# A change to a kernel

A Trainium2 kernel in Tile for eight cores. Each change is traced through the code before it is run; then its result is given, and at the end why.

## The inputs

From the reference program:

~~~python
kernel_name = 'mk_conv_seq_d2_conv_nchw512_r2_0c22c0'
~~~

The reference program's inputs, by name, type and shape, before any split over the cores:

~~~text
x: bfloat16 [4, 256, 32, 32]
L0_conv_Wb: bfloat16 [256, 256]
L0_conv_Wc: bfloat16 [256, 256]
L0_conv_Wd: bfloat16 [256, 256]
L0_conv_gamma: bfloat16 [1]
L1_conv_gamma: bfloat16 [256]
L1_conv_beta: bfloat16 [256]
L1_conv_wq: bfloat16 [256, 256]
L1_conv_bq: bfloat16 [256]
L1_conv_wk: bfloat16 [256, 256]
L1_conv_bk: bfloat16 [256]
L1_conv_wv: bfloat16 [256, 256]
L1_conv_bv: bfloat16 [256]
L1_conv_wp: bfloat16 [256, 256]
L1_conv_bp: bfloat16 [256]
~~~

## The kernel

This version passes the check below.

~~~python
import contextlib
from concourse import bass, mybir
from concourse.libnrt import (
    PhysicalAddress,
    get_dma_mask_from_physical,
    logical_to_physical_core_id,
)
BF = mybir.dt.bfloat16
F32 = mybir.dt.float32
I32 = mybir.dt.int32
ACT = mybir.ActivationFunctionType
ALU = mybir.AluOpType
AX = mybir.AxisListType
ET = mybir.EngineType
P = 128
GROUPS = [list(range(8))]
CHUNKS = [(0, 256), (256, 128), (384, 128)]
NORM2_MAX = 480.0
RECIP_MIN, RECIP_MAX = 1e-30, 1e24
def input_shard_spec():
    return {"x": (("core_a", "core_b"), None, None, None)}
def _phys(arm, rank):
    lg = arm.logical - arm.logical % 8 + rank
    return logical_to_physical_core_id(lg, arm.node_id_4)
def _route(arm, rank):
    ph = _phys(arm, rank)
    pa = PhysicalAddress.from_phys(ph, node_id=arm.node_id_4)
    mask = get_dma_mask_from_physical(arm.pa.phys, pa.phys)
    return dict(pid=pa.pnc, routing_id=pa.rid, dma_engine_mask=mask)
def _incs(arm, ranks):
    return sum(
        bin(get_dma_mask_from_physical(_phys(arm, r), arm.pa.phys)).count("1")
        for r in ranks
    )
def kernel(tc, ins, outs):
    nc = tc.nc
    x, out = ins["x"], outs[0]
    pe, act, dve, pool = nc.tensor, nc.scalar, nc.vector, nc.gpsimd
    Exp = ACT.Exp
    xv = x[0].rearrange("(t p) h w -> p t (h w)", p=P)
    ov = out[:, :, :, :].rearrange("b (t p) h w -> b p t (h w)", p=P)
    with contextlib.ExitStack() as es:
        cst = es.enter_context(tc.tile_pool(name="cst", bufs=1))
        big = es.enter_context(tc.tile_pool(name="big", bufs=1))
        wk = es.enter_context(tc.tile_pool(name="wk", bufs=2))
        sm = es.enter_context(tc.tile_pool(name="sm", bufs=4))
        psb = es.enter_context(
            tc.tile_pool(name="psb", bufs=2, space=bass.MemoryType.PSUM)
        )
        psm = es.enter_context(
            tc.tile_pool(name="psm", bufs=4, space=bass.MemoryType.PSUM)
        )
        def mm(*a, **k):
            k.setdefault("skip_group_check", True)
            return pe.matmul(*a, **k)
        st_p = cst.tile([P, 4], F32, name="st_p")
        kp = big.tile([P, 2, 512], BF, name="kp")
        vp = big.tile([P, 4, 4, 65], BF, name="vp")
        fl8 = cst.tile([1, 8, 1], F32, name="fl8")
        gats = [
            [big.tile([P, 2, 2, 2, w], BF, name="gat%d%d" % (c, sd)) for sd in range(2)]
            for c, (n0, w) in enumerate(CHUNKS)
        ]
        fx1p = big.tile([P, 2, 512], BF, name="fx1p")
        fgat = big.tile([P, 8, 1024], BF, name="fgat")
        def wload(name, eng):
            t = big.tile([P, 2, 256], BF, name="n_" + name)
            eng.dma_start(
                out=t[:], in_=ins[name][:, :].rearrange("(t p) c -> p t c", p=P)
            )
            return t
        wb = wload("L0_conv_Wb", act)
        wc = wload("L0_conv_Wc", act)
        xs = big.tile([P, 2, 1024], BF, name="xs")
        act.dma_start(out=xs[:, :, 0:512], in_=xv[:, :, 0:512])
        act.preload_act_table_set("natural_log_exp_and_others")
        half = nc.sync.partition_id() % 2
        xq = big.tile([P, 2, 512], BF, name="xq")
        def qload(c):
            n0, w = CHUNKS[c]
            at = nc.sync.snap(half * w + 2 * n0)
            nc.sync.dma_start(out=xq[:, :, n0 : n0 + w], in_=xv[:, :, bass.ds(at, w)])
        qload(0)
        wd = wload("L0_conv_Wd", nc.sync)
        nc.sync.dma_start(out=xs[:, :, 512:1024], in_=xv[:, :, 512:1024])
        for c in range(1, len(CHUNKS)):
            qload(c)
        wq = wload("L1_conv_wq", nc.sync)
        wkk = wload("L1_conv_wk", nc.sync)
        wv = wload("L1_conv_wv", nc.sync)
        wp = wload("L1_conv_wp", nc.sync)
        with contextlib.ExitStack() as es2:
            cc = es2.enter_context(
                tc.collective(
                    replica_groups=GROUPS,
                    shared_outs=[st_p[:], kp[:], vp[:], fl8[:], fx1p[:], fgat[:]]
                    + [g[:] for gg in gats for g in gg],
                    sems=8 + 2 * len(CHUNKS),
                )
            )
            es2.enter_context(
                tc.manual_schedule(engines={ET.PE, ET.Activation, ET.DVE, ET.Pool})
            )
            s_st, s_k0, s_k1, s_v0, s_v1, s_fl, s_f0, s_f1 = cc.sems[:8]
            s_g = cc.sems[8:]
            wz = cst.tile([P, 512], BF, name="wz")
            dve.memset(wz[:], 0.0)
            avg = cst.tile([P, P], F32, name="avg")
            dve.memset(avg[:], 1.0 / P)
            ident = cst.tile([P, P], BF, name="ident")
            pool.memset(ident[:], 1.0)
            pool.affine_select(
                out=ident[:], in_=ident[:], compare_op=ALU.is_equal, fill=0.0, base=0,
                pattern=[[-1, P]], channel_multiplier=1,
            )
            g0b = cst.tile([P, 1], BF, name="g0b")
            pool.dma_start(
                out=g0b[:], in_=ins["L0_conv_gamma"][:].partition_broadcast(P)
            )
            dT = big.tile([P, 8, 257], BF, name="dT")
            pool.memset(dT[:, :, 256:257], 1.0)
            grp = cst.tile([P, 16, 8], F32, name="grp")
            pool.memset(grp[:], 1.0 / 8192)
            pool.affine_select(
                out=grp[:], in_=grp[:], compare_op=ALU.is_ge, fill=0.0, base=0,
                pattern=[[-8, 16], [0, 8]], channel_multiplier=1,
            )
            pool.affine_select(
                out=grp[:], in_=grp[:], compare_op=ALU.is_ge, fill=0.0, base=7,
                pattern=[[8, 16], [0, 8]], channel_multiplier=-1,
            )
            vrow = cst.tile([12, P], BF, name="vrow")
            for i, n in enumerate(["gamma", "beta", "bq", "bk", "bv", "bp"]):
                pool.dma_start(
                    out=vrow[2 * i : 2 * i + 2, :],
                    in_=ins["L1_conv_" + n][:].rearrange("(t p) -> t p", p=P),
                )
            ind = cst.tile([P, 2, 1], BF, name="ind")
            pool.memset(ind[:], 0.0)
            pool.memset(ind[0:64, 0:1, :], 1.0)
            pool.memset(ind[64:128, 1:2, :], 1.0)
            eps = cst.tile([P, 1], F32, name="eps")
            pool.memset(eps[:], 1e-5)
            ones = cst.tile([P, 1], F32, name="ones")
            pool.memset(ones[:], 1.0)
            v = big.tile([P, 4, 4, 65], BF, name="v")
            pool.memset(v[:, :, :, 64:65], 1.0)
            def spin(n):
                wps = psm.tile([P, 512], F32, name="wps", tag="m")
                for i in range(n):
                    mm(wps[:], wz[:, 0:P], wz[:], start=True, stop=True)
            spin(6)
            def copy(eng, o, i):
                (act.copy if eng is act else dve.tensor_copy)(out=o, in_=i)
            def wtrans(w, name, eng):
                ps = psm.tile([P, 2, 256], BF, name="ps_wt", tag="m")
                for ot in range(2):
                    for ct in range(2):
                        pe.transpose(
                            ps[:, ct, ot * P : (ot + 1) * P],
                            w[:, ot, ct * P : (ct + 1) * P],
                            ident[:],
                        )
                t = big.tile([P, 2, 256], BF, name="t_" + name)
                if eng is None:
                    return t, ps
                copy(eng, t[:], ps[:])
                return t
            a_sb = big.tile([P, 2, 256], BF, name="a_sb")
            for ct in range(2):
                aps = psm.tile([P, 256], F32, name="aps", tag="m")
                for ot in range(2):
                    mm(
                        aps[:], wb[:, ot, ct * P : (ct + 1) * P], wc[:, ot, :],
                        start=(ot == 0), stop=(ot == 1),
                    )
                copy((dve, act)[ct], a_sb[:, ct, :], aps[:])
            z = big.tile([P, 2, 512], BF, name="z")
            def Z(hf, ea, eb):
                n = slice(256 * hf, 256 * hf + 256)
                for mt in range(2):
                    zp = psm.tile([P, 256], F32, name="zp", tag="m")
                    for ct in range(2):
                        mm(
                            zp[:], a_sb[:, ct, mt * P : (mt + 1) * P], xq[:, ct, n],
                            start=(ct == 0), stop=(ct == 1),
                        )
                    copy((ea, eb)[mt], z[:, mt, n], zp[:])
            g0 = cst.tile([P, 1], F32, name="g0")
            dps = psm.tile([P, 2, 256], BF, name="dps", tag="m")
            wdT = big.tile([P, 2, 256], BF, name="wdT")
            def WDT():
                for ot in range(2):
                    for ct in range(2):
                        pe.transpose(
                            dps[:, ct, ot * P : (ot + 1) * P],
                            wd[:, ot, ct * P : (ct + 1) * P], ident[:],
                        )
                dve.tensor_copy(out=g0[:], in_=g0b[:])
                dve.tensor_scalar(
                    out=wdT[:], in0=dps[:], scalar1=g0[:], scalar2=None, op0=ALU.mult
                )
            def DT(jp, eng):
                dp = psm.tile([P, 2, 256], F32, name="dp", tag="m")
                for jj in range(2):
                    j = 2 * jp + jj
                    for ct in range(2):
                        mm(
                            dp[:, jj, :], xs[:, ct, j * P : (j + 1) * P], wdT[:, ct, :],
                            start=(ct == 0), stop=(ct == 1),
                        )
                copy(eng, dT[:, 2 * jp : 2 * jp + 2, 0:256], dp[:])
            x1 = big.tile([P, 2, 512], BF, name="x1")
            junk = big.tile([P, 2, P], BF, name="junk")
            sta = cst.tile([P, 4, 4], F32, name="sta")
            shift = cst.tile([P, 1], F32, name="shift")
            rs4 = cst.tile([P, 4], F32, name="rs4")
            ex, accL, ats, xas = {}, {}, {}, {}
            def SHIFT():
                sp = psm.tile([P, P], F32, name="sh", tag="m")
                for ct in range(2):
                    mm(sp[:], xs[:, ct, 0:P], z[:, ct, 0:P], start=(ct == 0), stop=(ct == 1))
                nmx = cst.tile([P, 1], F32, name="nmx0")
                dve.reduce_max(out=nmx[:], in_=sp[:], axis=AX.X, negate=True)
                return nmx
            def SHIFT2(nmx):
                sp = psm.tile([P, 1], F32, name="sh2", tag="m")
                mm(sp[:], avg[:], nmx[:], start=True, stop=True)
                dve.tensor_copy(out=shift[:], in_=sp[:])
            def L0S(s, mid=None):
                hf, m0 = s // 2, 4 * (s % 2)
                sp = psb.tile([P, 4, 256], F32, name="sp", tag="b")
                for jj in range(4):
                    j = m0 + jj
                    for ct in range(2):
                        mm(
                            sp[:, jj, :], xs[:, ct, j * P : (j + 1) * P],
                            z[:, ct, 256 * hf : 256 * hf + 256],
                            start=(ct == 0), stop=(ct == 1),
                        )
                    if mid and jj == 1:
                        mid()
                e = ex[s] = wk.tile([P, 4, 256], BF, name="ex")
                act.activation(out=e[:], in_=sp[:], func=Exp, bias=shift[:])
            def L0PV(s):
                hf, m0 = s // 2, 4 * (s % 2)
                for ii in range(2):
                    i = 2 * hf + ii
                    if m0 == 0:
                        accL[i] = psm.tile([P, 257], F32, name="accL", tag="m")
                    for jj in range(4):
                        mm(
                            accL[i][:], ex[s][:, jj, ii * P : (ii + 1) * P],
                            dT[:, m0 + jj, :], start=(m0 + jj == 0), stop=(m0 + jj == 7),
                        )
            def L0N(i, eng):
                dve.reciprocal(out=rs4[:, i : i + 1], in_=accL[i][:, 256:257])
                at = ats[i] = wk.tile([P, 256], BF, name="at")
                if eng is act:
                    act.activation(
                        out=at[:], in_=accL[i][:, 0:256], func=ACT.Copy,
                        scale=rs4[:, i : i + 1],
                    )
                else:
                    dve.tensor_scalar(
                        out=at[:], in0=accL[i][:, 0:256], scalar1=rs4[:, i : i + 1],
                        scalar2=None, op0=ALU.mult,
                    )
            def L0X(i, pl, tag):
                n = slice(i * P, (i + 1) * P)
                xas[i] = []
                for ct in range(2):
                    xa = pl.tile([P, P], F32, name="xa", tag=tag)
                    mm(xa[:], ident[:], xq[:, ct, n], start=True, stop=False)
                    xas[i].append(xa)
            def L0A(i):
                n = slice(i * P, (i + 1) * P)
                xa = xas[i]
                for ct in range(2):
                    mm(
                        xa[ct][:], ats[i][:, ct * P : (ct + 1) * P], ident[:],
                        start=False, stop=True,
                    )
                for ct in range(2):
                    dve.tensor_scalar(
                        out=x1[:, ct, n], in0=xa[ct][:], scalar1=1.0, scalar2=0.0,
                        op0=ALU.mult, op1=ALU.add, accum_out=sta[:, ct, i : i + 1],
                    )
                    act.activation(
                        out=junk[:, 1 - ct, :], in_=xa[1 - ct][:], func=ACT.Square,
                        accum_out=sta[:, 3 - ct, i : i + 1],
                    )
            Z(0, dve, act)
            WDT()
            nmx = SHIFT()
            L0S(0, lambda: SHIFT2(nmx))
            DT(0, dve)
            Z(1, act, act)
            L0S(1)
            DT(1, dve)
            DT(2, dve)
            DT(3, dve)
            L0PV(0)
            L0S(2)
            L0PV(1)
            L0N(0, dve)
            L0N(1, dve)
            L0S(3)
            L0X(0, psm, "m")
            L0A(0)
            L0X(1, psm, "m")
            L0A(1)
            L0PV(2)
            wqT = wtrans(wq, "wq", dve)
            L0PV(3)
            L0N(2, act)
            L0N(3, dve)
            spin(2)
            L0X(2, psb, "b")
            L0X(3, psm, "m")
            L0A(2)
            L0A(3)
            st_o = cst.tile([P, 4], F32, name="st_o")
            dve.tensor_reduce(out=st_o[:], in_=sta[:], axis=AX.X, op=ALU.add)
            def send_peer(dst, src, sem):
                for arm in tc.SwitchCoreId([ET.Pool], n=256):
                    cc.remote_dma(
                        dst, src, remote_sem=sem, **_route(arm, (arm.logical % 8) ^ 1)
                    )
            send_peer(st_p[:], st_o[:], s_st)
            vps = psm.tile([P, 12], BF, name="vps", tag="m")
            pe.transpose(vps[:], vrow[:], ident[:12, :12])
            vec = cst.tile([P, 6, 2], F32, name="vec")
            dve.tensor_copy(out=vec[:].rearrange("p a b -> p (a b)"), in_=vps[:])
            vecb = cst.tile([P, 6, 2], BF, name="vecb")
            dve.tensor_copy(out=vecb[:].rearrange("p a b -> p (a b)"), in_=vps[:])
            GA, BE, BQ, BK, BV, BP = range(6)
            wkT = wtrans(wkk, "wk", act)
            wvT = wtrans(wv, "wv", act)
            xg = big.tile([P, 2, 512], BF, name="xg")
            for ct in range(2):
                dve.tensor_scalar(
                    out=xg[:, ct, :], in0=x1[:, ct, :], scalar1=vec[:, GA, ct : ct + 1],
                    scalar2=None, op0=ALU.mult,
                )
            gps = psm.tile([P, 4], F32, name="gps", tag="m")
            grp2 = grp[:].rearrange("p a b -> p (a b)")
            mm(gps[:], grp2, st_o[:], start=True, stop=False)
            spin(2)
            cc.wait_inc(s_st, 16, acquire=[st_p[:]])
            mm(gps[:], grp2, st_p[:], start=False, stop=True)
            nvar = cst.tile([P, 2], F32, name="nvar")
            gmean = cst.tile([P, 2], F32, name="gmean")
            dve.tensor_copy(out=gmean[:], in_=gps[:, 0:2])
            for ct in range(2):
                dve.scalar_tensor_tensor(
                    out=nvar[:, ct : ct + 1], in0=gmean[:, ct : ct + 1],
                    scalar=gmean[:, ct : ct + 1], in1=gps[:, 2 + ct : 3 + ct],
                    op0=ALU.mult, op1=ALU.subtract,
                )
            mg = cst.tile([P, 2], F32, name="mg")
            dve.tensor_tensor(out=mg[:], in0=gmean[:], in1=vec[:, GA, :], op=ALU.mult)
            lnv = cst.tile([P, 2], F32, name="lnv")
            act.activation(out=lnv[:], in_=nvar[:], func=ACT.Ln, bias=eps[:], scale=-1.0)
            rstd = cst.tile([P, 2], F32, name="rstd")
            act.activation(out=rstd[:], in_=lnv[:], func=Exp, scale=-0.5)
            bps = psm.tile([P, 4, 2], F32, name="bps", tag="m")
            bias = cst.tile([P, 4, 2], F32, name="bias")
            for s, w in ((0, wqT), (1, wkT), (2, wvT)):
                for ot in range(2):
                    for ct in range(2):
                        mm(
                            bps[:, s, ot : ot + 1], w[:, ct, ot * P : (ot + 1) * P],
                            vecb[:, BE, ct : ct + 1],
                            start=(s == 0 and ot == 0 and ct == 0), stop=True,
                        )
            dve.tensor_tensor(
                out=bias[:, 0:3, :], in0=bps[:, 0:3, :], in1=vec[:, BQ : BV + 1, :], op=ALU.add
            )
            bvb = cst.tile([P, 2], BF, name="bvb")
            dve.tensor_copy(out=bvb[:], in_=bias[:, 2, :])
            spin(4)
            hn = big.tile([P, 2, 512], BF, name="hn")
            for hf in range(2):
                n = slice(256 * hf, 256 * hf + 256)
                for ct in range(2):
                    dve.tensor_scalar(
                        out=hn[:, ct, n], in0=xg[:, ct, n], scalar1=mg[:, ct : ct + 1],
                        scalar2=rstd[:, ct : ct + 1], op0=ALU.subtract, op1=ALU.mult,
                    )
            q = big.tile([P, 2, 512], BF, name="q")
            k = big.tile([P, 2, 512], BF, name="k")
            def proj(dst, w, b, hp, eng, lo=0, hi=512):
                pq = psm.tile([P, 512], F32, name="pq", tag="m")
                for ct in range(2):
                    mm(
                        pq[:, lo:hi], w[:, ct, hp * P : (hp + 1) * P], hn[:, ct, lo:hi],
                        start=(ct == 0), stop=(ct == 1),
                    )
                bb = bias[:, b, hp : hp + 1]
                if eng is act:
                    act.activation(
                        out=dst[:, hp, lo:hi], in_=pq[:, lo:hi], func=ACT.Identity, bias=bb
                    )
                else:
                    dve.tensor_scalar(
                        out=dst[:, hp, lo:hi], in0=pq[:, lo:hi], scalar1=bb, scalar2=None,
                        op0=ALU.add,
                    )
            def vproj(jp):
                pv = psm.tile([P, 2, 256], F32, name="pv", tag="m")
                for jj in range(2):
                    j = 2 * jp + jj
                    for ct in range(2):
                        mm(
                            pv[:, jj, :], hn[:, ct, j * P : (j + 1) * P], wvT[:, ct, :],
                            start=(ct == 0), stop=(ct == 1),
                        )
                dve.tensor_copy(
                    out=v[:, 2 * jp : 2 * jp + 2, :, 0:64],
                    in_=pv[:].rearrange("p a (h d) -> p a h d", h=4),
                )
            NC = len(CHUNKS)
            steps = []
            for c, (n0, w) in enumerate(CHUNKS):
                order = [(0, 0), (1, 0), (0, 1), (1, 1)]
                if c == NC - 1:
                    order = [(0, 0), (0, 1), (1, 0), (1, 1)]
                for hp, side in order:
                    nj = 512 // w
                    for j0 in range(0, 4, nj):
                        steps.append((c, hp, side, j0, nj))
            ids = [(c, hp if c == NC - 1 else 0) for c, hp, _, _, _ in steps]
            pts = {}
            def S(t):
                c, hp, side, j0, nj = steps[t]
                n0, w = CHUNKS[c]
                sp = psb.tile([P, 2, nj, w], F32, name="sp2", tag="b")
                ks = (k, kp)[side]
                for jj in range(nj):
                    j = j0 + jj
                    for h in range(2):
                        mm(
                            sp[:, h, jj, :],
                            ks[64 * h : 64 * h + 64, hp, j * P : (j + 1) * P],
                            q[64 * h : 64 * h + 64, hp, n0 : n0 + w],
                            start=True, stop=True,
                        )
                pt = pts[t] = wk.tile([P, 2, nj, w], BF, name="pt", tag="pt", bufs=4)
                act.activation(out=pt[:], in_=sp[:], func=Exp, scale=0.125)
            accs = {}
            def PV(t):
                c, hp, side, j0, nj = steps[t]
                n0, w = CHUNKS[c]
                g = ids[t][1]
                first = ids.index(ids[t]) == t
                last = t + 1 == len(steps) or ids[t + 1] != ids[t]
                split = c == NC - 1
                if first:
                    for i in range(w // P):
                        accs[c, g, i] = psm.tile(
                            [P, 2 if split else 4, 65], F32, name="acc", tag="m"
                        )
                vs = (v, vp)[side]
                for i in range(w // P):
                    for jj in range(nj):
                        for h in range(2):
                            mm(
                                accs[c, g, i][:, h if split else 2 * hp + h, :],
                                pts[t][:, h, jj, i * P : (i + 1) * P],
                                vs[:, j0 + jj, 2 * hp + h, :],
                                start=(first and jj == 0 and h == 0),
                                stop=(last and jj == nj - 1 and h == 1),
                            )
            at2s, ans = {}, {}
            def NORM(c, g, i):
                acc = accs[c, g, i]
                nh = 2 if c == NC - 1 else 4
                rc = sm.tile([P, nh, 1], F32, name="rc%d" % nh)
                dve.reciprocal(out=rc[:], in_=acc[:, :, 64:65])
                an = ans[c, g, i] = wk.tile([P, nh, 64], BF, name="an%d" % nh)
                dve.tensor_tensor(
                    out=an[:], in0=acc[:, :, 0:64],
                    in1=rc[:].to_broadcast([P, nh, 64]), op=ALU.mult,
                )
            def TR(c, g, i):
                an = ans[c, g, i][:].rearrange("p h d -> p (h d)")
                nt_ = 1 if c == NC - 1 else 2
                tp2 = psm.tile([P, nt_, P], BF, name="tp2", tag="m")
                for ct in range(nt_):
                    pe.transpose(tp2[:, ct, :], an[:, ct * P : (ct + 1) * P], ident[:])
                if (c, g) not in at2s:
                    at2s[c, g] = wk.tile([P, nt_, CHUNKS[c][1]], BF, name="at2_%d" % nt_)
                dve.tensor_copy(out=at2s[c, g][:, :, i * P : (i + 1) * P], in_=tp2[:])
            def rsc(c):
                return gats[c][0][:, 0, :, 0, :]
            def PROJ(c):
                n0, w = CHUNKS[c]
                pr = psm.tile([P, 2, w], F32, name="pr", tag="m")
                for ot in range(2):
                    for ct in range(2):
                        mm(
                            pr[:, ot, :], wpT[:, ct, ot * P : (ot + 1) * P],
                            at2s[c, 0][:, ct, :], start=(ct == 0), stop=(ct == 1),
                        )
                for ot in range(2):
                    dve.scalar_tensor_tensor(
                        out=rsc(c)[:, ot, :], in0=pr[:, ot, :], scalar=bias[:, 3, ot : ot + 1],
                        in1=x1[:, ot, n0 : n0 + w], op0=ALU.add, op1=ALU.add,
                    )
            prl = {}
            def PROJL(part):
                c = NC - 1
                n0, w = CHUNKS[c]
                if part == 0:
                    prl[0] = psb.tile([P, 2, 512], F32, name="prl", tag="b")
                    for ot in range(2):
                        mm(
                            prl[0][:, ot, 0:w], ident[:], x1[:, ot, n0 : n0 + w],
                            start=True, stop=False,
                        )
                for ot in range(2):
                    mm(
                        prl[0][:, ot, 0:w], wpT[:, part, ot * P : (ot + 1) * P],
                        at2s[c, part][:, 0, :], start=False, stop=(part == 1),
                    )
                if part == 1:
                    act.activation(
                        out=rsc(c)[:, 0, :], in_=prl[0][:, 0, 0:w], func=ACT.Identity,
                        bias=bias[:, 3, 0:1],
                    )
                    dve.tensor_scalar(
                        out=rsc(c)[:, 1, :], in0=prl[0][:, 1, 0:w], scalar1=bias[:, 3, 1:2],
                        scalar2=None, op0=ALU.add,
                    )
            def SEND(c, sa, sb):
                n0, w = CHUNKS[c]
                lastc = c == NC - 1
                engs = [ET.Pool, ET.SP] + ([ET.Activation] if lastc else [])
                for arm in tc.SwitchCoreId(engs, n=256):
                    rank = arm.logical % 8
                    if rank:
                        for t in range(2):
                            cc.remote_dma(
                                gats[c][rank // 4][:, rank // 2 % 2, t, rank % 2, :],
                                rsc(c)[:, t, :],
                                remote_sem=(sa, sb)[rank // 4], **_route(arm, 0),
                            )
                    else:
                        for sd, sem in ((0, sa), (1, sb)):
                            g = gats[c][sd]
                            eng = act if (lastc and sd == 0) else nc.sync
                            cc.wait_inc(
                                sem, 2 * _incs(arm, range(4 * sd + 1 - sd, 4 * sd + 4)),
                                acquire=[g[:]] if sd else [g[:, 0, :, 1, :], g[:, 1]],
                            )
                            for b in range(2):
                                eng.dma_start(
                                    out=ov[2 * sd + b][:, :, 2 * n0 : 2 * (n0 + w)],
                                    in_=g[:, b].rearrange("p t g n -> p t (g n)"),
                                )
            def check_scores():
                nps = psm.tile([P, 16, 2], F32, name="nps", tag="m")
                for a in range(2):
                    for hp in range(2):
                        for i in range(4):
                            mm(
                                nps[:, 8 * a + 4 * hp + i, :],
                                sq[:, a, hp, i * P : (i + 1) * P],
                                ind[:].rearrange("p a b -> p (a b)"),
                                start=(a == 0 and hp == 0 and i == 0), stop=True,
                            )
                okt = cst.tile([P, 32], F32, name="okt")
                cnt = cst.tile([P, 2], F32, name="cnt")
                dve.tensor_scalar(
                    out=okt[:], in0=nps[:].rearrange("p a b -> p (a b)"),
                    scalar1=NORM2_MAX, scalar2=0.0, op0=ALU.is_le, op1=ALU.add,
                    accum_out=cnt[:, 0:1],
                )
                cl = cst.tile([P, 4], F32, name="cl")
                dve.tensor_scalar(
                    out=cl[:], in0=rs4[:], scalar1=RECIP_MIN, scalar2=RECIP_MAX,
                    op0=ALU.max, op1=ALU.min,
                )
                ok4 = cst.tile([P, 4], F32, name="ok4")
                dve.scalar_tensor_tensor(
                    out=ok4[:], in0=cl[:], scalar=1.0, in1=rs4[:],
                    op0=ALU.mult, op1=ALU.is_equal, accum_out=cnt[:, 1:2],
                )
                return cnt
            proj(q, wqT, 0, 0, dve, 0, 256)
            proj(k, wkT, 1, 0, act, 0, 256)
            proj(k, wkT, 1, 0, dve, 256, 512)
            send_peer(kp[:, 0, :], k[:, 0, :], s_k0)
            S(0)
            proj(q, wqT, 0, 1, dve, 0, 256)
            S(1)
            proj(k, wkT, 1, 1, dve)
            send_peer(kp[:, 1, :], k[:, 1, :], s_k1)
            vproj(0)
            S(2)
            vproj(1)
            wpT = wtrans(wp, "wp", dve)
            send_peer(
                vp[:].rearrange("p a h d -> p (a h d)"),
                v[:].rearrange("p a h d -> p (a h d)"), s_v0,
            )
            S(3)
            PV(0)
            for ot in range(2):
                for ct in range(2):
                    mm(
                        bps[:, 3, ot : ot + 1], wpT[:, ct, ot * P : (ot + 1) * P],
                        bvb[:, ct : ct + 1], start=(ot == 0 and ct == 0), stop=True,
                    )
            dve.tensor_tensor(
                out=bias[:, 3, :], in0=bps[:, 3, :], in1=vec[:, BP, :], op=ALU.add
            )
            cc.wait_inc(s_k0, 16, acquire=[kp[:, 0, :]])
            cc.wait_inc(s_k1, 16, acquire=[kp[:, 1, :]])
            cc.wait_inc(s_v0, 16, acquire=[vp[:]])
            PV(1)
            nt = len(steps)
            todo = []
            for t in range(2, nt):
                if t + 2 < nt:
                    S(t + 2)
                PV(t)
                if t == 2:
                    proj(q, wqT, 0, 0, dve, 256, 512)
                    proj(q, wqT, 0, 1, dve, 256, 512)
                if t == 3:
                    sq = big.tile([P, 2, 2, 512], BF, name="sq")
                    for a, s in ((0, q), (1, k)):
                        dve.tensor_tensor(out=sq[:, a], in0=s[:], in1=s[:], op=ALU.mult)
                if todo:
                    todo.pop(0)()
                if t == 5:
                    cnt = check_scores()
                if t == 6:
                    cps = psm.tile([1, 1], F32, name="cps", tag="m")
                    mm(cps[:], cnt[:, 0:1], ones[:], start=True, stop=False)
                    mm(cps[:], cnt[:, 1:2], ones[:], start=False, stop=True)
                    fl = cst.tile([1, 1], F32, name="fl")
                    dve.tensor_copy(out=fl[:], in_=cps[:])
                    cc.remote_dma_broadcast_einops(
                        fl8[:], fl[:], remote_sem=s_fl, repeat="R p f -> S p R f"
                    )
                c, g = ids[t]
                if t + 1 == nt or ids[t + 1] != ids[t]:
                    n_i = CHUNKS[c][1] // P
                    for i in range(n_i):
                        NORM(c, g, i)
                    todo.append(lambda c=c, g=g, n_i=n_i: [TR(c, g, i) for i in range(n_i)])
                    if c < NC - 1:
                        def fin(c=c):
                            PROJ(c)
                            SEND(c, s_g[2 * c], s_g[2 * c + 1])
                        todo.append(fin)
            while len(todo) > 1:
                todo.pop(0)()
            PROJL(0)
            todo.pop(0)()
            PROJL(1)
            SEND(NC - 1, s_g[2 * NC - 2], s_g[2 * NC - 1])
            cc.wait_inc(s_fl, 16, acquire=[fl8[:]])
            tot = cst.tile([1, 1], F32, name="tot")
            dve.tensor_reduce(
                out=tot[:], in_=fl8[:].rearrange("p a b -> p (a b)"), axis=AX.X, op=ALU.add
            )
            bad = cst.tile([1, 1], I32, name="bad")
            dve.tensor_scalar(
                out=bad[:], in0=tot[:], scalar1=float(8 * P * 36), scalar2=None,
                op0=ALU.not_equal,
            )
~~~

## The check

Each version is built for the chip and then run in the instruction-level simulator with its race detector on. The run must end, and the outputs must be finite and agree with the reference within bounds. A version can fail by a data race, a semaphore race, a deadlock, NaN or inf, wrong values, a read of memory that it has not written, or a refusal by the build. The simulator fills memory that was never written with NaN and refuses most reads of bytes that still belong to an earlier tile. Tile gives a tile its slot at its first write; tiles of one tag take their slots in the order in which the code first writes them, while other ready work may be reordered; a deadlock over slots is found when the kernel is built.

## Change 1, to the kernel above

~~~diff
--- before.py
+++ after.py
@@ -54,6 +54,7 @@
             k.setdefault("skip_group_check", True)
             return pe.matmul(*a, **k)
         st_p = cst.tile([P, 4], F32, name="st_p")
+        dTp = big.tile([P, 4, 257], BF, name="dTp")
         kp = big.tile([P, 2, 512], BF, name="kp")
         vp = big.tile([P, 4, 4, 65], BF, name="vp")
         fl8 = cst.tile([1, 8, 1], F32, name="fl8")
@@ -71,20 +72,20 @@
             return t
         wb = wload("L0_conv_Wb", act)
         wc = wload("L0_conv_Wc", act)
-        xs = big.tile([P, 2, 1024], BF, name="xs")
-        act.dma_start(out=xs[:, :, 0:512], in_=xv[:, :, 0:512])
         act.preload_act_table_set("natural_log_exp_and_others")
         half = nc.sync.partition_id() % 2
         xq = big.tile([P, 2, 512], BF, name="xq")
-        def qload(c):
+        xp = big.tile([P, 2, 512], BF, name="xp")
+        def xload(t, c, peer):
             n0, w = CHUNKS[c]
-            at = nc.sync.snap(half * w + 2 * n0)
-            nc.sync.dma_start(out=xq[:, :, n0 : n0 + w], in_=xv[:, :, bass.ds(at, w)])
-        qload(0)
+            at = nc.sync.snap(2 * n0 + w - half * w if peer else half * w + 2 * n0)
+            nc.sync.dma_start(out=t[:, :, n0 : n0 + w], in_=xv[:, :, bass.ds(at, w)])
+        xload(xq, 0, False)
         wd = wload("L0_conv_Wd", nc.sync)
-        nc.sync.dma_start(out=xs[:, :, 512:1024], in_=xv[:, :, 512:1024])
         for c in range(1, len(CHUNKS)):
-            qload(c)
+            xload(xq, c, False)
+        for c in range(len(CHUNKS)):
+            xload(xp, c, True)
         wq = wload("L1_conv_wq", nc.sync)
         wkk = wload("L1_conv_wk", nc.sync)
         wv = wload("L1_conv_wv", nc.sync)
@@ -93,16 +94,16 @@
             cc = es2.enter_context(
                 tc.collective(
                     replica_groups=GROUPS,
-                    shared_outs=[st_p[:], kp[:], vp[:], fl8[:], fx1p[:], fgat[:]]
+                    shared_outs=[st_p[:], dTp[:], kp[:], vp[:], fl8[:], fx1p[:], fgat[:]]
                     + [g[:] for gg in gats for g in gg],
-                    sems=8 + 2 * len(CHUNKS),
+                    sems=9 + 2 * len(CHUNKS),
                 )
             )
             es2.enter_context(
                 tc.manual_schedule(engines={ET.PE, ET.Activation, ET.DVE, ET.Pool})
             )
-            s_st, s_k0, s_k1, s_v0, s_v1, s_fl, s_f0, s_f1 = cc.sems[:8]
-            s_g = cc.sems[8:]
+            s_st, s_k0, s_k1, s_v0, s_v1, s_fl, s_f0, s_f1, s_dT = cc.sems[:9]
+            s_g = cc.sems[9:]
             wz = cst.tile([P, 512], BF, name="wz")
             dve.memset(wz[:], 0.0)
             avg = cst.tile([P, P], F32, name="avg")
@@ -117,7 +118,7 @@
             pool.dma_start(
                 out=g0b[:], in_=ins["L0_conv_gamma"][:].partition_broadcast(P)
             )
-            dT = big.tile([P, 8, 257], BF, name="dT")
+            dT = big.tile([P, 4, 257], BF, name="dT")
             pool.memset(dT[:, :, 256:257], 1.0)
             grp = cst.tile([P, 16, 8], F32, name="grp")
             pool.memset(grp[:], 1.0 / 8192)
@@ -150,6 +151,11 @@
                 for i in range(n):
                     mm(wps[:], wz[:, 0:P], wz[:], start=True, stop=True)
             spin(6)
+            def send_peer(dst, src, sem):
+                for arm in tc.SwitchCoreId([ET.Pool], n=256):
+                    cc.remote_dma(
+                        dst, src, remote_sem=sem, **_route(arm, (arm.logical % 8) ^ 1)
+                    )
             def copy(eng, o, i):
                 (act.copy if eng is act else dve.tensor_copy)(out=o, in_=i)
             def wtrans(w, name, eng):
@@ -196,6 +202,7 @@
                             dps[:, ct, ot * P : (ot + 1) * P],
                             wd[:, ot, ct * P : (ct + 1) * P], ident[:],
                         )
+            def WDT2():
                 dve.tensor_copy(out=g0[:], in_=g0b[:])
                 dve.tensor_scalar(
                     out=wdT[:], in0=dps[:], scalar1=g0[:], scalar2=None, op0=ALU.mult
@@ -206,7 +213,7 @@
                     j = 2 * jp + jj
                     for ct in range(2):
                         mm(
-                            dp[:, jj, :], xs[:, ct, j * P : (j + 1) * P], wdT[:, ct, :],
+                            dp[:, jj, :], xq[:, ct, j * P : (j + 1) * P], wdT[:, ct, :],
                             start=(ct == 0), stop=(ct == 1),
                         )
                 copy(eng, dT[:, 2 * jp : 2 * jp + 2, 0:256], dp[:])
@@ -219,7 +226,7 @@
             def SHIFT():
                 sp = psm.tile([P, P], F32, name="sh", tag="m")
                 for ct in range(2):
-                    mm(sp[:], xs[:, ct, 0:P], z[:, ct, 0:P], start=(ct == 0), stop=(ct == 1))
+                    mm(sp[:], xq[:, ct, 0:P], z[:, ct, 0:P], start=(ct == 0), stop=(ct == 1))
                 nmx = cst.tile([P, 1], F32, name="nmx0")
                 dve.reduce_max(out=nmx[:], in_=sp[:], axis=AX.X, negate=True)
                 return nmx
@@ -228,22 +235,22 @@
                 mm(sp[:], avg[:], nmx[:], start=True, stop=True)
                 dve.tensor_copy(out=shift[:], in_=sp[:])
             def L0S(s, mid=None):
-                hf, m0 = s // 2, 4 * (s % 2)
+                hf, xk = s // 2, (xq, xp)[s % 2]
                 sp = psb.tile([P, 4, 256], F32, name="sp", tag="b")
-                for jj in range(4):
-                    j = m0 + jj
-                    for ct in range(2):
-                        mm(
-                            sp[:, jj, :], xs[:, ct, j * P : (j + 1) * P],
+                for j in range(4):
+                    for ct in range(2):
+                        mm(
+                            sp[:, j, :], xk[:, ct, j * P : (j + 1) * P],
                             z[:, ct, 256 * hf : 256 * hf + 256],
                             start=(ct == 0), stop=(ct == 1),
                         )
-                    if mid and jj == 1:
-                        mid()
+                if mid:
+                    mid()
                 e = ex[s] = wk.tile([P, 4, 256], BF, name="ex")
                 act.activation(out=e[:], in_=sp[:], func=Exp, bias=shift[:])
             def L0PV(s):
                 hf, m0 = s // 2, 4 * (s % 2)
+                d = (dT, dTp)[s % 2]
                 for ii in range(2):
                     i = 2 * hf + ii
                     if m0 == 0:
@@ -251,7 +258,7 @@
                     for jj in range(4):
                         mm(
                             accL[i][:], ex[s][:, jj, ii * P : (ii + 1) * P],
-                            dT[:, m0 + jj, :], start=(m0 + jj == 0), stop=(m0 + jj == 7),
+                            d[:, jj, :], start=(m0 + jj == 0), stop=(m0 + jj == 7),
                         )
             def L0N(i, eng):
                 dve.reciprocal(out=rs4[:, i : i + 1], in_=accL[i][:, 256:257])
@@ -294,12 +301,15 @@
             WDT()
             nmx = SHIFT()
             L0S(0, lambda: SHIFT2(nmx))
+            WDT2()
             DT(0, dve)
+            DT(1, dve)
             Z(1, act, act)
+            send_peer(
+                dTp[:].rearrange("p a b -> p (a b)"), dT[:].rearrange("p a b -> p (a b)"), s_dT
+            )
+            cc.wait_inc(s_dT, 16, acquire=[dTp[:]])
             L0S(1)
-            DT(1, dve)
-            DT(2, dve)
-            DT(3, dve)
             L0PV(0)
             L0S(2)
             L0PV(1)
@@ -308,25 +318,20 @@
             L0S(3)
             L0X(0, psm, "m")
             L0A(0)
+            L0PV(2)
             L0X(1, psm, "m")
             L0A(1)
-            L0PV(2)
-            wqT = wtrans(wq, "wq", dve)
+            L0X(2, psb, "b")
             L0PV(3)
             L0N(2, act)
-            L0N(3, dve)
-            spin(2)
-            L0X(2, psb, "b")
+            L0N(3, act)
+            wqT = wtrans(wq, "wq", dve)
+            spin(1)
+            L0A(2)
             L0X(3, psm, "m")
-            L0A(2)
             L0A(3)
             st_o = cst.tile([P, 4], F32, name="st_o")
             dve.tensor_reduce(out=st_o[:], in_=sta[:], axis=AX.X, op=ALU.add)
-            def send_peer(dst, src, sem):
-                for arm in tc.SwitchCoreId([ET.Pool], n=256):
-                    cc.remote_dma(
-                        dst, src, remote_sem=sem, **_route(arm, (arm.logical % 8) ^ 1)
-                    )
             send_peer(st_p[:], st_o[:], s_st)
             vps = psm.tile([P, 12], BF, name="vps", tag="m")
             pe.transpose(vps[:], vrow[:], ident[:12, :12])
@@ -446,7 +451,7 @@
                             q[64 * h : 64 * h + 64, hp, n0 : n0 + w],
                             start=True, stop=True,
                         )
-                pt = pts[t] = wk.tile([P, 2, nj, w], BF, name="pt", tag="pt", bufs=4)
+                pt = pts[t] = wk.tile([P, 2, nj, w], BF, name="pt", tag="pt", bufs=7)
                 act.activation(out=pt[:], in_=sp[:], func=Exp, scale=0.125)
             accs = {}
             def PV(t):
@@ -549,7 +554,7 @@
                     else:
                         for sd, sem in ((0, sa), (1, sb)):
                             g = gats[c][sd]
-                            eng = act if (lastc and sd == 0) else nc.sync
+                            eng = pool if c == 1 else act if (lastc and sd == 0) else nc.sync
                             cc.wait_inc(
                                 sem, 2 * _incs(arm, range(4 * sd + 1 - sd, 4 * sd + 4)),
                                 acquire=[g[:]] if sd else [g[:, 0, :, 1, :], g[:, 1]],
@@ -588,81 +593,98 @@
                     op0=ALU.mult, op1=ALU.is_equal, accum_out=cnt[:, 1:2],
                 )
                 return cnt
-            proj(q, wqT, 0, 0, dve, 0, 256)
-            proj(k, wkT, 1, 0, act, 0, 256)
+            def bias_p():
+                for ot in range(2):
+                    for ct in range(2):
+                        mm(
+                            bps[:, 3, ot : ot + 1], wpT[:, ct, ot * P : (ot + 1) * P],
+                            bvb[:, ct : ct + 1], start=(ot == 0 and ct == 0), stop=True,
+                        )
+                dve.tensor_tensor(
+                    out=bias[:, 3, :], in0=bps[:, 3, :], in1=vec[:, BP, :], op=ALU.add
+                )
+            proj(q, wqT, 0, 0, act, 0, 256)
+            proj(k, wkT, 1, 0, dve, 0, 256)
             proj(k, wkT, 1, 0, dve, 256, 512)
             send_peer(kp[:, 0, :], k[:, 0, :], s_k0)
             S(0)
             proj(q, wqT, 0, 1, dve, 0, 256)
+            proj(k, wkT, 1, 1, dve, 0, 256)
             S(1)
-            proj(k, wkT, 1, 1, dve)
+            proj(k, wkT, 1, 1, dve, 256, 512)
             send_peer(kp[:, 1, :], k[:, 1, :], s_k1)
+            S(2)
             vproj(0)
-            S(2)
+            S(3)
             vproj(1)
-            wpT = wtrans(wp, "wp", dve)
             send_peer(
                 vp[:].rearrange("p a h d -> p (a h d)"),
                 v[:].rearrange("p a h d -> p (a h d)"), s_v0,
             )
-            S(3)
-            PV(0)
-            for ot in range(2):
-                for ct in range(2):
-                    mm(
-                        bps[:, 3, ot : ot + 1], wpT[:, ct, ot * P : (ot + 1) * P],
-                        bvb[:, ct : ct + 1], start=(ot == 0 and ct == 0), stop=True,
-                    )
-            dve.tensor_tensor(
-                out=bias[:, 3, :], in0=bps[:, 3, :], in1=vec[:, BP, :], op=ALU.add
-            )
+            wpT = wtrans(wp, "wp", dve)
             cc.wait_inc(s_k0, 16, acquire=[kp[:, 0, :]])
             cc.wait_inc(s_k1, 16, acquire=[kp[:, 1, :]])
             cc.wait_inc(s_v0, 16, acquire=[vp[:]])
+            S(4)
+            PV(0)
+            bias_p()
+            S(5)
             PV(1)
-            nt = len(steps)
-            todo = []
-            for t in range(2, nt):
-                if t + 2 < nt:
-                    S(t + 2)
-                PV(t)
-                if t == 2:
-                    proj(q, wqT, 0, 0, dve, 256, 512)
-                    proj(q, wqT, 0, 1, dve, 256, 512)
-                if t == 3:
-                    sq = big.tile([P, 2, 2, 512], BF, name="sq")
-                    for a, s in ((0, q), (1, k)):
-                        dve.tensor_tensor(out=sq[:, a], in0=s[:], in1=s[:], op=ALU.mult)
-                if todo:
-                    todo.pop(0)()
-                if t == 5:
-                    cnt = check_scores()
-                if t == 6:
-                    cps = psm.tile([1, 1], F32, name="cps", tag="m")
-                    mm(cps[:], cnt[:, 0:1], ones[:], start=True, stop=False)
-                    mm(cps[:], cnt[:, 1:2], ones[:], start=False, stop=True)
-                    fl = cst.tile([1, 1], F32, name="fl")
-                    dve.tensor_copy(out=fl[:], in_=cps[:])
-                    cc.remote_dma_broadcast_einops(
-                        fl8[:], fl[:], remote_sem=s_fl, repeat="R p f -> S p R f"
-                    )
-                c, g = ids[t]
-                if t + 1 == nt or ids[t + 1] != ids[t]:
-                    n_i = CHUNKS[c][1] // P
-                    for i in range(n_i):
-                        NORM(c, g, i)
-                    todo.append(lambda c=c, g=g, n_i=n_i: [TR(c, g, i) for i in range(n_i)])
-                    if c < NC - 1:
-                        def fin(c=c):
-                            PROJ(c)
-                            SEND(c, s_g[2 * c], s_g[2 * c + 1])
-                        todo.append(fin)
-            while len(todo) > 1:
-                todo.pop(0)()
+            sq = big.tile([P, 2, 2, 512], BF, name="sq")
+            dve.tensor_tensor(out=sq[:, 1], in0=k[:], in1=k[:], op=ALU.mult)
+            S(6)
+            PV(2)
+            proj(q, wqT, 0, 0, dve, 256, 512)
+            S(7)
+            PV(3)
+            proj(q, wqT, 0, 1, dve, 256, 512)
+            S(8)
+            PV(4)
+            dve.tensor_tensor(out=sq[:, 0], in0=q[:], in1=q[:], op=ALU.mult)
+            PV(5)
+            S(9)
+            PV(6)
+            S(10)
+            PV(7)
+            NORM(0, 0, 0)
+            NORM(0, 0, 1)
+            S(11)
+            PV(8)
+            TR(0, 0, 0)
+            TR(0, 0, 1)
+            S(12)
+            PV(9)
+            PROJ(0)
+            SEND(0, s_g[0], s_g[1])
+            cnt = check_scores()
+            S(13)
+            PV(10)
+            S(14)
+            PV(11)
+            NORM(1, 0, 0)
+            cps = psm.tile([1, 1], F32, name="cps", tag="m")
+            mm(cps[:], cnt[:, 0:1], ones[:], start=True, stop=False)
+            mm(cps[:], cnt[:, 1:2], ones[:], start=False, stop=True)
+            fl = cst.tile([1, 1], F32, name="fl")
+            dve.tensor_copy(out=fl[:], in_=cps[:])
+            cc.remote_dma_broadcast_einops(
+                fl8[:], fl[:], remote_sem=s_fl, repeat="R p f -> S p R f"
+            )
+            S(15)
+            PV(12)
+            TR(1, 0, 0)
+            PV(13)
+            NORM(2, 0, 0)
+            PROJ(1)
+            SEND(1, s_g[2], s_g[3])
+            PV(14)
+            TR(2, 0, 0)
+            PV(15)
+            NORM(2, 1, 0)
             PROJL(0)
-            todo.pop(0)()
+            TR(2, 1, 0)
             PROJL(1)
-            SEND(NC - 1, s_g[2 * NC - 2], s_g[2 * NC - 1])
+            SEND(2, s_g[4], s_g[5])
             cc.wait_inc(s_fl, 16, acquire=[fl8[:]])
             tot = cst.tile([1, 1], F32, name="tot")
             dve.tensor_reduce(
~~~

### Trace

1. The diff in order.
 - New `dTp` `[P,4,257]` BF in `big`, added to `shared_outs`.
 - `xs` goes. `xp` `[P,2,512]` arrives, and `xload` replaces `qload`, with six snapped offsets on SP.
 - `sems` becomes `9 + 6 = 15`, with `s_dT` at index 8 and `s_g = cc.sems[9:]`.
 - `dT` shrinks to 4 blocks. `send_peer` is defined earlier.
 - `WDT` splits, and `WDT2` holds the DVE part that reads `dps`.
 - `DT` and `SHIFT` read `xq`. `L0S` picks `(xq, xp)[s % 2]`, and `mid` runs after all four blocks. `L0PV` picks `(dT, dTp)[s % 2]`.
 - Only `DT(0)` and `DT(1)` are called. The `s_dT` send and wait come after `Z(1)`.
 - `L0PV`, `L0X`, `L0N` and `wtrans` are reordered, and `L0N(3)` moves to ACT.
 - `pt` goes to `bufs=7`. The chunk 1 output DMAs move to `pool`.
 - The step loop is written out by hand, with `bias_p` and different waits and projections.

2. Offsets. Own chunk c starts at `half * w + 2 * n0`; the peer's at `2 * n0 + w - half * w`.
 - Chunk 0: half 0 gives own 0, peer 256; half 1 gives own 256, peer 0.
 - Chunk 1 (n0=256, w=128): 512 and 640, swapped for half 1.
 - Chunk 2: 768 and 896. The last end is 1024, in bounds.
 The peer rank is `(arm.logical % 8) ^ 1`, so its half is the other one, and its `xq` holds the columns of the local `xp` in the same order. All 1024 keys appear once. The new form is an integer minus a register expression. It lies in [2*n0, 2*n0+w], and nothing printed shows a refusal.

3. Do key blocks and value blocks match? `L0S(0)` scores against `xq` and `L0PV(0)` uses `dT`, which `DT` made from `xq` blocks 0..3 (`jp` 0 and 1). `L0S(1)` scores against `xp` and `L0PV(1)` uses `dTp`, the peer's `dT`. Start falls at `m0 + jj == 0` (s even) and stop at 7 (s odd, jj=3). The blocks pair up.

4. Who writes `dTp` column 256? `pool.memset(dT[:, :, 256:257], 1.0)` covers all 4 blocks, and the send carries the whole `p (a b)` row of 1028 elements, ones included. The denominator in `accL[i][:, 256:257]` therefore sums 1024 terms. Nothing local writes `dTp`, and nothing changes `dT` after the send.

5. Shift. Each core now averages negated maxima over its own first 128 keys. `avg` spreads one number to every partition, numerator and denominator share it, and no exponential crosses cores, so it cancels. Only range could suffer. The scores are of the same kind as before, apart from the diagonal, and no size for them is printed.

6. Could the exchange lock up? `DT(0)`, `DT(1)` and `Z(1)` precede the send, and none needs peer data. The wait `cc.wait_inc(s_dT, 16, acquire=[dTp[:]])` follows the send in code. Both cores can send before either waits, whichever engine holds the wait. Only this transfer signals `s_dT`; `s_g = cc.sems[9:]` has six entries, indices 0..5 used. No semaphore is shared by two waits.

7. Slots of `psm` (four, one bank each) and `psb` (two, two banks each): 8 banks in all. Live sets in code order:
 - `dps` lives from `WDT` to `WDT2`, with `sh` and then `sh2` beside it: 2.
 - `dp`, `dp`, `zp`, `zp` are each drained by an earlier-coded copy.
 - `L0PV(0)` opens `accL[0]` and `accL[1]`; `L0N(0)` and `L0N(1)` end them before `L0X(0)`.
 - After `L0A(0)`, `L0PV(2)` opens `accL[2..3]`, then `L0X(1, psm)` takes two more: exactly 4. `L0A(1)` needs no slot and frees two.
 - `L0X(2, psb)` takes both b slots. Their last users, the `sp` of s=2 and s=3, end with exps issued earlier.
 - `wqT` and `spin(1)` come after `L0N(2)` and `L0N(3)`; then `L0X(3)` takes 2.
 No first write depends on a release coded later.

8. Small rings. `ex` has 2: `L0S(2)` follows `L0PV(0)`, and `L0S(3)` follows `L0PV(1)`. `at` has 2: `ats[2]` and `ats[3]` come after `L0A(0)` and `L0A(1)`. Both fit.

9. `L0N(3, act)`: the DVE reciprocal reads `accL[3]`, then ACT reads it with `scale=rs4[:, 3:4]`, a true dependency. ACT may meanwhile read `accL[2]`, which is another bank. The PSUM page of the Trainium skill makes any two engines in one bank and quadrant collide; here the shared tile is ordered by `rs4`.

10. Steps by number: 0..7 are chunk 0 (0,1 hp0 own; 2,3 hp1 own; 4,5 hp0 peer; 6,7 hp1 peer). 8..11 are chunk 1: hp0 own, hp1 own, hp0 peer, hp1 peer. 12..15 are chunk 2: hp0 own, hp0 peer, hp1 own, hp1 peer.
 - `S(0)` and `S(1)` need `q[:,0,0:256]` and `k[:,0,:]`, projected first.
 - `S(2)` needs `q[:,1,0:256]` and `k[:,1,0:256]`, both before it. `S(3)` needs `k[:,1,256:512]`, projected after `S(1)`.
 - `S(4)` reads `kp[:,0]`, with all three waits above it.
 - `S(8)` needs `q[:,0,256:384]`, projected after `PV(2)`. `S(9)` needs hp1, projected after `PV(3)`.
 - `sq[:, 0]` follows both late q projections.
 Each of 0..15 occurs once as `S` and once as `PV`, every `S` first.

11. `pt` ring: `S(0)`..`S(4)` before `PV(0)` gives 5 live, and each later pair keeps 5: `S(8)` holds 4..8. Seven slots suffice. `sp2` uses two slots, and each exp is coded with its `S`, so ACT frees them in order.

12. `psm` in this part: `bps` stays live to `bias_p`, with `accs[0,0,0]` and `accs[0,0,1]`: 3. `bias_p` ends `bps`; its start clears bits only after `bps[:, 0:3]` was read. A `pq` beside two accs is 3. `NORM(0,0,*)` precedes `PV(8)`. Then acc plus `tp2`, `tp2`, `pr` or `nps` turn over with DVE drains: at most 3 together. `NORM(1,0,0)` follows `PV(11)`, its last. `NORM(2,0,0)` follows `PV(13)` and `NORM(2,1,0)` follows `PV(15)`. `prl` takes a b slot after `S(15)`.

13. Tail operands: `TR(2,0,0)` writes `at2s[2,0]` before `PROJL(0)`, and `TR(2,1,0)` writes `at2s[2,1]` before `PROJL(1)`. `PROJ(1)` follows `TR(1,0,0)`. `wpT` and `bias[:,3]` exist before `PROJ(0)`. `an4` has 2 slots, and the third `NORM` follows `TR(0,0,0)`.

14. `eng = pool if c == 1`: Pool is in `engs`, the source is SBUF and the target DRAM, and no dtype differs from the SP form of the copy, which cannot cast. Rank 0's Pool may sit waiting for chunk 1 from its peers. Everything they need from rank 0 (`dT`, statistics, k, v) was sent earlier on that queue, and the flag broadcast precedes `SEND(1)`. No cycle. Output columns 512..768 overlap no other chunk.

15. Space: `xs` −4096, `xp` +2048, `dT` and `dTp` together 0, `pt` +6144: about 4 KiB more. The large tiles (16 KiB `fgat`, 16 KiB `gats`, the rest mostly 1 to 4 KiB each) stay far below 208 KiB.

16. Weighing: no fault was met. The riskiest new access is the read of `dTp` in `L0PV(1)`. It is closed by `cc.wait_inc(s_dT, 16, acquire=[dTp[:]])`, together with the matching column order of `xp`. What remains open is the builder's handling of the snapped expression and the exponent range. A pass is expected.

Verdict before the run: it passes the check (chance of passing: 84 in 100).

### Result

The version passed the check.

## Why change 1 passed

A near version read memory that it had not written, or went out of bounds:

~~~text
concourse.bass_interp.WorkerFailure: Worker process crashed during simulation: 1 (exit code 1), 2 (exit code 1), 3 (exit code 1), 4 (exit code 1), 5 (exit code 1), 6 (exit code 1), 7 (exit code 1), 8 (exit code 1)
Worker 1 raised RuntimeError: Attempt to read data for sbuf tensor shift_210 (id: 46) accessed memory that's uninitialized
(The other workers' errors are in this exception's `raised`, and on stderr.)
~~~

From that version to this one:

~~~diff
--- before.py
+++ after.py
@@ -235,5 +235,5 @@
                 mm(sp[:], avg[:], nmx[:], start=True, stop=True)
                 dve.tensor_copy(out=shift[:], in_=sp[:])
-            def L0S(s):
+            def L0S(s, mid=None):
                 hf, xk = s // 2, (xq, xp)[s % 2]
                 sp = psb.tile([P, 4, 256], F32, name="sp", tag="b")
@@ -245,4 +245,6 @@
                             start=(ct == 0), stop=(ct == 1),
                         )
+                if mid:
+                    mid()
                 e = ex[s] = wk.tile([P, 4, 256], BF, name="ex")
                 act.activation(out=e[:], in_=sp[:], func=Exp, bias=shift[:])
@@ -299,7 +301,6 @@
             WDT()
             nmx = SHIFT()
-            L0S(0)
+            L0S(0, lambda: SHIFT2(nmx))
             WDT2()
-            SHIFT2(nmx)
             DT(0, dve)
             DT(1, dve)
~~~

The version passed. The place most easily broken is `shift`. `L0S` ends with `act.activation(out=e[:], in_=sp[:], func=Exp, bias=shift[:])`, and only `SHIFT2` writes `shift`, through `dve.tensor_copy(out=shift[:], in_=sp[:])`.

In the near version `L0S(0)` had no `mid`, and `SHIFT2(nmx)` stood after it and `WDT2()`. The first exponential in the code therefore preceded the only write of its bias. The message names that tensor: "Attempt to read data for sbuf tensor shift_210 ... uninitialized". It does not name the reader, but only the activation in `L0S` reads `shift`, and of its four calls only `L0S(0)` was coded before `SHIFT2(nmx)`.

Here `L0S(0, lambda: SHIFT2(nmx))` calls `mid()` after the score matmuls and before the activation, so the write comes first in the code and Tile makes the read wait for it. The deciding rule comes from code and message: a read coded before the only write has nothing to wait for. The passing kernel before the change was protected likewise, with `mid()` at `jj == 1`.

The new exchange also holds: `acquire=[dTp[:]]` makes later reads of `dTp` on this core, first in `L0PV(1)`, wait for 16. The call itself holds no engine.

On a chip. No chip run of this version is shown, and a pass in the simulator leaves that open.

The trace in hindsight. The forecast was right, but the decisive access was only half examined: step 1 notes that "`mid` runs after all four blocks" and step 5 treats the value of `shift`, yet no step sets its write before its first read. Step 16 names `dTp` as riskiest, which is sound but is not what the near version broke.

Step 6, "whichever engine holds the wait": none does; later reads of `dTp` wait.

Step 11, "each later pair keeps 5": `PV(4)` and `PV(5)` run between `S(8)` and `S(9)`, so `S(9)` holds 6..9, which is 4. Seven slots still suffice.

The result settles the two doubts left open in step 16 for this check: the snapped offset builds, and the exponent range holds for the test's inputs.

To carry over. When a change moves a callback or helper that writes a shared tile such as an activation's bias, find the first reader in code order and check that the only write is coded before it.
